# A change to a kernel

A Trainium2 kernel in Tile for eight cores. Each change is traced through the code before it is run; then its result is given, and at the end why.

## The inputs

From the reference program:

~~~python
kernel_name = 'mk_flamingo_gated_d1_seqx_r4_d47246'
~~~

The reference program's inputs, by name, type and shape, before any split over the cores:

~~~text
x: bfloat16 [4, 1024, 256]
ctx_1024: bfloat16 [4, 64, 256]
g_xattn: bfloat16 [1]
g_ffn: bfloat16 [1]
L0_xattn_Wq: bfloat16 [256, 256]
L0_xattn_Wk: bfloat16 [256, 256]
L0_xattn_Wv: bfloat16 [256, 256]
L0_xattn_gru_wih: bfloat16 [768, 256]
L0_xattn_gru_whh: bfloat16 [768, 256]
L0_xattn_gru_bih: bfloat16 [768]
L0_xattn_gru_bhh: bfloat16 [768]
L0_xattn_slot_norm_w: bfloat16 [256]
L0_xattn_input_norm_w: bfloat16 [256]
L0_ffn_gate_w: bfloat16 [16, 256]
L0_ffn_up_w: bfloat16 [16, 1024, 256]
L0_ffn_up_b: bfloat16 [16, 1024]
L0_ffn_gw: bfloat16 [16, 1024, 256]
L0_ffn_gb: bfloat16 [16, 1024]
L0_ffn_down_w: bfloat16 [16, 256, 1024]
L0_ffn_down_b: bfloat16 [16, 256]
L0_ffn_sh_gate_w: bfloat16 [512, 256]
L0_ffn_sh_up_w: bfloat16 [512, 256]
L0_ffn_sh_down_w: bfloat16 [256, 512]
~~~

## The kernel

This version passes the check below. Parts that the changes do not touch are left out, as marked.

~~~python
import concourse.bass as bass
import concourse.tile as tile
from concourse import mybir
BF = mybir.dt.bfloat16
F16 = mybir.dt.float16
F32 = mybir.dt.float32
U32 = mybir.dt.uint32
ALU = mybir.AluOpType
ACT = mybir.ActivationFunctionType
AX = mybir.AxisListType
ET = mybir.EngineType
RG = [list(range(8))]
CORES = ("core_a", "core_b", "hbm")
ROUNDS = 6
def input_shard_spec():
    return {
        "x": (None, CORES, None),
        "L0_ffn_up_w": (CORES, None, None),
        "L0_ffn_up_b": (CORES, None),
        "L0_ffn_gw": (CORES, None, None),
        "L0_ffn_gb": (CORES, None),
        "L0_ffn_down_w": (CORES, None, None),
        "L0_ffn_down_b": (CORES, None),
    }
def kernel(tc, ins, outs):
    nc = tc.nc
    hd = nc.dram_tensor("hd_rows", [4096, 256], F16)
    dd = [nc.dram_tensor(f"dd_rows{e}", [4096, 256], BF) for e in range(2)]
    with tc.sbuf_pool(name="cst", bufs=1) as P, tc.sbuf_pool(name="wk", bufs=2) as W, \
            tc.psum_pool(name="ps", bufs=1) as PS:
        with tc.manual_schedule(engines={ET.PE, ET.Activation, ET.DVE, ET.Pool, ET.SP}):
            body(tc, nc, ins, outs[0], hd, dd, P, W, PS)
def body(tc, nc, ins, out, hd, dd, P, W, PS):
    V, A, G, T, S = nc.vector, nc.scalar, nc.gpsimd, nc.tensor, nc.sync
    BUFS = {"r": 2, "z": 2, "hn": 2, "m": 1, "wt": 1}
    def ps(tag, shape, dt=F32):
        return PS.tile(shape, dt, tag=tag, name=f"ps_{tag}", bufs=BUFS[tag])
    def after(d, target, why):
        tc.add_manual_dep(d.ins, target.ins.name, mybir.DependencyInfo(
            mybir.DependencyClass.Sync, mybir.DependencyReason.DATA), reason=why)
    def rowsplit(ap):
        return ap.rearrange("(c p) f -> p c f", p=128)
    ctx_sb = P.tile([128, 2, 256], BF, name="ctx_sb")
    S.dma_start(out=ctx_sb[:], in_=ins["ctx_1024"][:, :, :].rearrange("(i j) m f -> (j m) i f", i=2))
    x_sb = P.tile([128, 4, 256], BF, name="x_sb")
    for i in range(2):
        S.dma_start(out=x_sb[:, 2 * i:2 * i + 2, :], in_=ins["x"][2 * i:2 * i + 2, :, :].rearrange("b p f -> p b f"))
    wk_sb = P.tile([128, 2, 256], BF, name="wk_sb")
    A.dma_start(out=wk_sb[:], in_=rowsplit(ins["L0_xattn_Wk"][:, :]))
    wq_sb = P.tile([128, 2, 256], BF, name="wq_sb")
    A.dma_start(out=wq_sb[:], in_=rowsplit(ins["L0_xattn_Wq"][:, :]))
    wih_sb = P.tile([128, 6, 256], BF, name="wih_sb")
    whh_sb = P.tile([128, 6, 256], BF, name="whh_sb")
    wv_sb = P.tile([128, 2, 256], BF, name="wv_sb")
    rows = P.tile([16, 128], BF, name="rows")
    S.dma_start(out=rows[0:2, :], in_=ins["L0_xattn_slot_norm_w"][:].rearrange("(c p) -> c p", p=128))
    S.dma_start(out=rows[2:4, :], in_=ins["L0_xattn_input_norm_w"][:].rearrange("(c p) -> c p", p=128))
    S.dma_start(out=rows[4:10, :], in_=ins["L0_xattn_gru_bih"][:].rearrange("(c p) -> c p", p=128))
    S.dma_start(out=rows[10:16, :], in_=ins["L0_xattn_gru_bhh"][:].rearrange("(c p) -> c p", p=128))
    S.dma_start(out=wv_sb[:], in_=rowsplit(ins["L0_xattn_Wv"][:, :]))
    S.dma_start(out=wih_sb[:], in_=rowsplit(ins["L0_xattn_gru_wih"][:, :]))
    S.dma_start(out=whh_sb[:], in_=rowsplit(ins["L0_xattn_gru_whh"][:, :]))
    bhn_row = P.tile([1, 256], BF, name="bhn_row")
    S.dma_start(out=bhn_row[:], in_=ins["L0_xattn_gru_bhh"][512:768].rearrange("(o f) -> o f", o=1))
    g_row = P.tile([1, 2], BF, name="g_row")
    S.dma_start(out=g_row[0:1, 0:1], in_=ins["g_xattn"][:].rearrange("(o f) -> o f", o=1))
    S.dma_start(out=g_row[0:1, 1:2], in_=ins["g_ffn"][:].rearrange("(o f) -> o f", o=1))
    gate_sb = P.tile([16, 256], BF, name="gate_sb")
    S.dma_start(out=gate_sb[:], in_=ins["L0_ffn_gate_w"][:, :])
    shg_sb = P.tile([128, 4, 256], BF, name="shg_sb")
    shu_sb = P.tile([128, 4, 256], BF, name="shu_sb")
    shd_sb = P.tile([128, 2, 512], BF, name="shd_sb")
    S.dma_start(out=shg_sb[:], in_=rowsplit(ins["L0_ffn_sh_gate_w"][:, :]))
    S.dma_start(out=shu_sb[:], in_=rowsplit(ins["L0_ffn_sh_up_w"][:, :]))
    rows2 = P.tile([32, 128], BF, name="rows2")
    db_row = P.tile([1, 2, 256], BF, name="db_row")
    raww = P.tile([128, 2, 2, 8, 256], BF, name="raww", tag="big0")
    upw, gww = raww[:, 0], raww[:, 1]
    dww = P.tile([128, 2, 2, 1024], BF, name="dww", tag="big2")
    wbf = P.tile([128, 512], BF, name="wbf")
    V.memset(wbf[:], 0.0)
    ones32 = P.tile([128, 128], F32, name="ones32")
    G.memset(ones32[:], 1.0)
    id32 = P.tile([128, 128], F32, name="id32")
    G.affine_select(out=id32[:], in_=ones32[:], compare_op=ALU.is_equal, fill=0.0, base=0,
                    pattern=[[-1, 128]], channel_multiplier=1)
    mhalf = P.tile([128, 8], F32, name="mhalf")
    G.memset(mhalf[:], -0.5)
    tiny = P.tile([128, 2], F32, name="tiny")
    V.memset(tiny[:], 0.0)
    A.activation(tiny[:, 0:1], tiny[:, 1:2], ACT.Tanh)
    onesc = P.tile([128, 1], F16, name="onesc")
    V.memset(onesc[:], 1.0)
    onesbf = P.tile([128, 128], BF, name="onesbf")
    V.memset(onesbf[:], 1.0)
    idbf = P.tile([128, 128], BF, name="idbf")
    V.tensor_copy(idbf[:], id32[:])
    id16 = P.tile([128, 128], F16, name="id16")
    V.tensor_copy(id16[:], id32[:])
    idh16 = P.tile([128, 128], F16, name="idh16")
    V.tensor_scalar(idh16[:], id32[:], 0.5, None, op0=ALU.mult)
    ones1 = P.tile([1, 512], BF, name="ones1")
    V.memset(ones1[:], 1.0)
    def keep_warm(n, tag="wt"):
        p = ps(tag, [128, 512])
        for _ in range(n):
            T.matmul(p[:], lhsT=wbf[:, 0:128], rhs=wbf[:], start=True, stop=True)
    keep_warm(7)
    xT = P.tile([128, 2, 512], BF, name="xT")
    pxT = ps("wt", [128, 8, 128], BF)
    for b in range(4):
        for c in range(2):
            T.transpose(pxT[:, 4 * c + b, :], x_sb[:, b, 128 * c:128 * (c + 1)], idbf[:])
    pr = ps("m", [128, 16], BF)
    T.transpose(pr[:], rows[:], idbf[0:16, 0:16])
    cols = P.tile([128, 16], F32, name="cols")
    A.copy(cols[:], pr[:])
    wslot16 = P.tile([128, 2], F32, name="wslot16")
    A.activation(wslot16[:], cols[:, 0:2], ACT.Copy, scale=0.0625)
    junk = P.tile([128, 256], BF, name="junk")
    cs = P.tile([128, 2], F32, name="cs")
    for i in range(2):
        V.scalar_tensor_tensor(junk[:], ctx_sb[:, i, :], 1.0, ctx_sb[:, i, :], op0=ALU.mult, op1=ALU.mult, accum_out=cs[:, i:i + 1])
    vc = P.tile([128, 2], F32, name="vc")
    V.tensor_scalar(vc[:], cs[:], 1.0 / 256, 1e-6, op0=ALU.mult, op1=ALU.add)
    cr = P.tile([128, 2], F32, name="cr")
    G.tensor_tensor(cr[:], vc[:], mhalf[:, 0:2], op=ALU.pow)
    st6 = P.tile([128, 4, 6], F32, name="st6")
    mv = P.tile([128, 4, 2], F32, name="mv")
# ... lines 130 to 133 left out
    vx5t = P.tile([128, 4], F32, name="vx5")
    vx5 = vx5t[:]
    V.tensor_scalar(vx5, mv[:, :, 1], 1e-5, None, op0=ALU.add)
    rstdt = P.tile([128, 4], F32, name="rstd")
    rstd = rstdt[:]
    G.tensor_tensor(rstd, vx5, mhalf[:, 0:4], op=ALU.pow)
    wihT = P.tile([128, 2, 768], BF, name="wihT")
    whhT = P.tile([128, 2, 768], BF, name="whhT")
    def gruT(src, c, tag):
        p = ps(tag, [128, 6, 128], BF)
        for q in range(6):
            T.transpose(p[:, q, :], src[:, q, 128 * c:128 * (c + 1)], idbf[:])
        return p[:].rearrange("p q f -> p (q f)")
    pn = P.tile([128, 2, 256], F16, name="pn")
    for i in range(2):
        A.activation(pn[:, i, :], ctx_sb[:, i, :], ACT.Identity, scale=cr[:, i:i + 1])
    gq = P.tile([128, 2, 256], F16, name="gq")
    pgq = []
    for c in range(2):
# ... lines 153 to 155 left out
        pgq.append(p)
    pp = [ps("r", [128, 256], F16) for c in range(2)]
    for c in range(2):
        for i in range(2):
            T.transpose(pp[c][:, 128 * i:128 * (i + 1)], pn[:, i, 128 * c:128 * (c + 1)], id16[:])
    for c in range(2):
        A.copy(gq[:, c, :], pgq[c][:])
    pnT = P.tile([128, 2, 256], F16, name="pnT")
    for c in range(2):
        A.activation(pnT[:, c, :], pp[c][:], ACT.Identity, scale=cols[:, 2 + c:3 + c])
    V.tensor_copy(xT[:].rearrange("p c f -> p (c f)"), pxT[:].rearrange("p q f -> p (q f)"))
    pwv = ps("hn", [128, 2, 256], BF)
    for c in range(2):
        for q in range(2):
            T.transpose(pwv[:, c, 128 * q:128 * (q + 1)], wv_sb[:, q, 128 * c:128 * (c + 1)], idbf[:])
    at = P.tile([128, 2, 256], F16, name="at")
    for c in range(2):
        p = ps("z", [128, 256])
        for j in range(2):
            T.matmul(p[:], lhsT=gq[:, j, 128 * c:128 * (c + 1)], rhs=pnT[:, j, :], start=j == 0, stop=j == 1)
        A.activation(at[:, c, :], p[:], ACT.Identity, scale=wslot16[:, c:c + 1])
    wvT = P.tile([128, 2, 256], BF, name="wvT")
    A.copy(wvT[:].rearrange("p c f -> p (c f)"), pwv[:].rearrange("p c f -> p (c f)"))
    pwih = [gruT(wih_sb, 0, "hn"), None]
    nmr = P.tile([128, 4], F32, name="nmr")
    V.scalar_tensor_tensor(nmr[:], mv[:, :, 0], -1.0, rstd, op0=ALU.mult, op1=ALU.mult)
    s0 = P.tile([128, 4, 256], F16, name="s0")
    for b in range(3):
        V.tensor_scalar(s0[:, b, :], x_sb[:, b, :], mv[:, b, 0:1], rstd[:, b:b + 1], op0=ALU.subtract, op1=ALU.mult)
    A.activation(s0[:, 3, :], x_sb[:, 3, :], ACT.Identity, bias=nmr[:, 3:4], scale=rstd[:, 3:4])
    ms0 = P.tile([128, 4], F32, name="ms0")
    V.tensor_mul(ms0[:], rstd, rstd)
    V.tensor_mul(ms0[:], ms0[:], mv[:, :, 1])
    V.tensor_scalar(ms0[:], ms0[:], 1e-6, None, op0=ALU.add)
    rs = W.tile([128, 4], F32, name="rs")
    G.tensor_tensor(rs[:], ms0[:], mhalf[:, 0:4], op=ALU.pow)
    VT = P.tile([128, 2, 256], F16, name="VT")
    pvt = ps("z", [128, 2, 256])
    for c in range(2):
        for j in range(2):
            T.matmul(pvt[:, c, :], lhsT=wvT[:, j, 128 * c:128 * (c + 1)], rhs=pnT[:, j, :], start=j == 0, stop=j == 1)
    sl0 = P.tile([128, 2, 512], F16, name="sl0")
    p0 = [ps("r", [128, 2, 256], F16) for q in range(2)]
    for b in range(4):
        for c in range(2):
            T.transpose(p0[b // 2][:, c, 128 * (b % 2):128 * (b % 2 + 1)], s0[:, b, 128 * c:128 * (c + 1)], id16[:])
    A.copy(sl0[:, :, 0:256], p0[0][:])
    V.tensor_copy(wihT[:, 0, :], pwih[0])
    A.copy(sl0[:, :, 256:512], p0[1][:])
    V.tensor_copy(VT[:].rearrange("p c f -> p (c f)"), pvt[:].rearrange("p c f -> p (c f)"))
    sl = sl0
    brz = P.tile([128, 4], F32, name="brz")
    tg = P.tile([128, 2], F32, name="tg")
    blkc = P.tile([128, 2], F32, name="blkc")
    G.memset(blkc[:], 0.0)
    G.memset(blkc[0:64, 0:1], 1.0)
    G.memset(blkc[64:128, 1:2], 1.0)
    m80 = P.tile([128, 8], F32, name="m80")
    G.memset(m80[:], -80.0)
    ablk = P.tile([128, 2, 2, 128], F16, name="ablk")
    G.memset(ablk[:], 0.0)
    vp = P.tile([128, 2, 768], F16, name="vp")
    def zero_piece(k):
        e, i = k // 4, k % 4
        return S.dma_start(out=dd[e][1024 * i:1024 * (i + 1), :].rearrange("(p k a) f -> p k (a f)", p=128, k=4),
                           in_=wbf[:].unsqueeze(1).to_broadcast([128, 4, 512]))
    shgT = P.tile([128, 2, 512], BF, name="shgT")
    shuT = P.tile([128, 2, 512], BF, name="shuT")
    shdT = P.tile([128, 4, 256], BF, name="shdT")
    upT = P.tile([128, 2, 2, 1024], BF, name="upT")
    gwT = P.tile([128, 2, 2, 1024], BF, name="gwT")
    dwT = P.tile([128, 2, 8, 256], BF, name="dwT")
    def filler(name, tag="wt"):
        p = ps(tag, [128, 8, 128], BF)
        flat = p[:].rearrange("p q f -> p (q f)")
        if name in ("shg", "shu"):
            src, dst = (shg_sb, shgT) if name == "shg" else (shu_sb, shuT)
            for c in range(2):
                for q in range(4):
                    T.transpose(p[:, 4 * c + q, :], src[:, q, 128 * c:128 * (c + 1)], idbf[:])
            d = dst[:].rearrange("p c f -> p (c f)")
        elif name == "shd":
            for f in range(4):
                for q in range(2):
                    T.transpose(p[:, 2 * f + q, :], shd_sb[:, q, 128 * f:128 * (f + 1)], idbf[:])
            d = shdT[:].rearrange("p f d -> p (f d)")
        else:
# ... lines 243 to 254 left out
    def values(i):
        for n0, n1 in ((0, 512), (512, 768)):
            p = ps("r" if n0 == 0 else "z", [128, 512])
            for j in range(2):
                T.matmul(p[:, 0:n1 - n0], lhsT=VT[:, j, 128 * i:128 * (i + 1)], rhs=wihT[:, j, n0:n1], start=j == 0, stop=j == 1)
            (V.tensor_copy if i == 0 else A.copy)(vp[:, i, n0:n1], p[:, 0:n1 - n0])
    gw18 = P.tile([128, 2, 18], BF, name="gw18")
    gsq = P.tile([128, 2, 16], BF, name="gsq")
    ax = P.tile([128, 4, 18], F32, name="ax")
    wsum = P.tile([128, 16], F32, name="wsum")
    nrm = P.tile([128, 16], F32, name="nrm")
    lsend = P.tile([128, 8, 10], F32, name="lsend")
    def gate_weights():
        pgt = ps("wt", [128, 2, 16], BF)
        for c in range(2):
            T.transpose(pgt[:, c, :], gate_sb[:, 128 * c:128 * (c + 1)], idbf[0:16, 0:16])
        G.memset(gw18[:, :, 16:18], 1.0 / 256)
        V.tensor_copy(gw18[:, :, 0:16], pgt[:])
        V.scalar_tensor_tensor(gsq[:], gw18[:, :, 0:16], 1.01, gw18[:, :, 0:16], op0=ALU.mult, op1=ALU.mult)
    nsq = P.tile([128, 18], F32, name="nsq")
    def gate_sums():
        pq = ps("z", [128, 6, 18])
        for b in range(4):
            for c in range(2):
                T.matmul(pq[:, b, :], lhsT=xT[:, c, 128 * b:128 * (b + 1)], rhs=gw18[:, c, :], start=c == 0, stop=c == 1)
        for c in range(2):
            T.matmul(pq[:, 4, :], lhsT=onesbf[:], rhs=gw18[:, c, :], start=c == 0, stop=c == 1)
        for c in range(2):
            T.matmul(pq[:, 5, 0:16], lhsT=onesbf[:], rhs=gsq[:, c, :], start=c == 0, stop=c == 1)
        T.matmul(pq[:, 5, 16:18], lhsT=ones1[0:1, 0:128], rhs=g_row[:], start=True, stop=True)
        V.tensor_copy(ax[:], pq[:, 0:4, :])
        V.tensor_copy(wsum[:], pq[:, 4, 0:16])
        V.tensor_scalar(nsq[:], pq[:, 5, :], 1e-30, None, op0=ALU.add)
        A.activation(tg[:], nsq[:, 16:18], ACT.Tanh)
    def gate_norms():
        phalf = P.tile([128, 16], F32, name="phalf")
        G.memset(phalf[:], 0.5)
        G.tensor_tensor(nrm[:], nsq[:, 0:16], phalf[:], op=ALU.pow)
        G.tensor_copy(lsend[:, :, 8:10], nrm[:].rearrange("p (s e) -> p s e", e=2))
    FILL = {
        0: [None, None, None, None, "shg"],
        1: ["shu", "shd", ("u", 0, 0), ("u", 0, 1), ("g", 0, 0)],
        2: [("g", 0, 1), ("d", 0, 0), ("d", 0, 1), ("u", 1, 0), ("u", 1, 1)],
        3: [("g", 1, 0), ("g", 1, 1), ("d", 1, 0), ("d", 1, 1)],
    }
    def fill(it, k):
        if FILL[it][k] is None:
            return lambda: None
        return filler(FILL[it][k])
    sq = None
    rc = {}
    for it in range(3):
        pm = ps("m", [128, 512])
        psc = pm[:, 0:256].rearrange("p (b m) -> p b m", b=4)
        if it > 0:
# ... lines 310 to 313 left out
            ms = W.tile([128, 4], F32, name="ms")
            V.tensor_scalar(ms[:], pm[:, 256:260], 1.0 / 256, 1e-6, op0=ALU.mult, op1=ALU.add)
            rs = W.tile([128, 4], F32, name="rs")
            G.tensor_tensor(rs[:], ms[:], mhalf[:, 0:4], op=ALU.pow)
        for b in range(4):
            for c in range(2):
                T.matmul(psc[:, b, :], lhsT=sl[:, c, 128 * b:128 * (b + 1)], rhs=at[:, c, 64 * b:64 * (b + 1)], start=c == 0, stop=c == 1)
        def hid(tag, f0, c, bias):
            p = ps(tag, [128, 512])
            for j in range(2):
                T.matmul(p[:], lhsT=whhT[:, j, f0 + 128 * c:f0 + 128 * (c + 1)], rhs=sl[:, j, :], start=j == 0, stop=j == 1 and not bias)
            if bias:
                T.matmul(p[:], lhsT=bhn_row[0:1, 128 * c:128 * (c + 1)], rhs=ones1[:], start=False, stop=True)
            return p
        if it == 0:
            pwih[1] = gruT(wih_sb, 1, "hn")
            A.copy(wihT[:, 1, :], pwih[1])
            pwhh = [gruT(whh_sb, c, "hn" if c == 0 else "wt") for c in range(2)]
        else:
            if it == 1:
                gate_sums()
            else:
                routing_consts_a(rc, P, V, id32)
            gr = [hid("r", 0, c, False) for c in range(2)]
            e1 = fill(it, 1)
            e1()
        sc = W.tile([128, 4, 64], F32, name="sc")
        pt = []
        for i in range(2):
            V.tensor_mul(sc[:, 2 * i:2 * i + 2], psc[:, 2 * i:2 * i + 2], rs[:, 2 * i:2 * i + 2].unsqueeze(2).to_broadcast([128, 2, 64]))
        for i in range(2):
            p = ps("m" if i == 0 else "z", [128, 128])
            T.transpose(p[:], sc[:, 2 * i:2 * i + 2, :].rearrange("p b m -> p (b m)"), id32[:])
            pt.append(p)
        st = W.tile([128, 4], F32, name="st")
        ex = W.tile([128, 2, 128], F16, name="ex")
# ... lines 350 to 353 left out
        ev = W.tile([128, 8, 4], F32, name="ev")
        with tc.collective(replica_groups=RG, shared_outs=[ev[:]], sems=1) as cc:
            (sem,) = cc.sems
            inc = cc.remote_dma_broadcast_einops(ev[:], st[:], remote_sem=sem, repeat="R p f -> S p R f")
            cc.wait_inc(sem, inc, acquire=[ev[:]])
        e3 = lambda: None
        if it == 0:
            A.copy(whhT[:, 0, :], pwhh[0])
            V.tensor_copy(whhT[:, 1, :], pwhh[1])
            values(0)
            values(1)
# ... lines 365 to 369 left out
        else:
            if it == 1:
                routing_consts_pool(rc, P, G, ones32)
                gate_norms()
            else:
                routing_consts_b(rc, P, V, id32)
            e2_ = fill(it, 2)
            e2_()
            gn = [hid("hn", 512, c, True) for c in range(2)]
            e3 = fill(it, 3)
            gz = [hid("z", 256, c, False) for c in range(2)]
        dl = W.tile([128, 2, 8], F32, name="dl")
        for i in range(2):
            cmb = V.scalar_tensor_tensor(dl[:, i, :], ev[:, :, i], st[:, i:i + 1], m80[:], op0=ALU.subtract, op1=ALU.max)
        xe = W.tile([128, 2, 8], F32, name="xe")
        A.activation(xe[:], dl[:], ACT.Exp, scale=-1.0)
        e3()
        zs = W.tile([128, 2, 8], F32, name="zs")
        zt = W.tile([128, 2], F32, name="zt")
        for i in range(2):
            V.scalar_tensor_tensor(zs[:, i, :], xe[:, i, :], 1.0, ev[:, :, 2 + i], op0=ALU.mult, op1=ALU.mult, accum_out=zt[:, i:i + 1])
        zi = W.tile([128, 2], F32, name="zi")
        V.reciprocal(zi[:], zt[:])
        fc = W.tile([128, 2, 2], F16, name="fc")
        V.scalar_tensor_tensor(fc[:], zi[:].unsqueeze(2).to_broadcast([128, 2, 2]), 1024.0, blkc[:].unsqueeze(1).to_broadcast([128, 2, 2]), op0=ALU.mult, op1=ALU.mult)
        e2 = W.tile([128, 2, 128], F16, name="e2")
        for i in range(2):
            V.tensor_scalar(e2[:, i, :], ex[:, i, :], zi[:, i:i + 1], 1024.0, op0=ALU.mult, op1=ALU.mult)
        pu_ = ps("m", [128, 512])
        for i in range(2):
            T.matmul(pu_[:, 2 * i:2 * i + 2], lhsT=ex[:, i, :], rhs=fc[:, i, :], start=True, stop=True)
        if it == 0:
            gn.append(hid("hn", 512, 0, True))
        else:
            fill(it, 4)()
        ra = W.tile([128, 4], F32, name="ra")
        V.tensor_scalar(ra[:], pu_[:, 0:4], 1024e-6, None, op0=ALU.add)
        ri = W.tile([128, 4], F16, name="ri")
        with nc.allow_low_precision(reason="fp16 normaliser feeds an fp16 matmul"):
            V.reciprocal(ri[:], ra[:])
        rb = W.tile([128, 4, 64], F16, name="rb")
        V.tensor_copy(rb[:], ri[:].unsqueeze(2).to_broadcast([128, 4, 64]))
        pR = pu_[:, 256:512].rearrange("p (i t) -> p i t", i=2)
        for i in range(2):
            T.matmul(pR[:, i, :], lhsT=rb[:, 2 * i:2 * i + 2, :].rearrange("p j m -> p (j m)"), rhs=id16[:], start=True, stop=True)
        if it == 0:
            gn.append(hid("hn", 512, 1, True))
        for j in range(2):
            V.tensor_mul(ablk[64 * j:64 * (j + 1), :, j, :], e2[64 * j:64 * (j + 1)], pR[64 * j:64 * (j + 1)])
        def gx(p, f0, first):
            for i in range(2):
                T.matmul(p[:, 256 * i:256 * (i + 1)], lhsT=vp[:, i, f0:f0 + 128], rhs=ablk[:, i].rearrange("p j t -> p (j t)"),
                         start=first and i == 0, stop=True, skip_group_check=True)
# ... lines 423 to 443 left out
        def act(name, p, func, bias, scale):
            t = W.tile([128, 512], F16, name=name, bufs=1)
            A.activation(t[:], p[:], func, bias=bias, scale=scale)
            return t
        for c in range(2):
            gx(gr[c], 128 * c, False)
        if it == 0:
            gz = [hid("z", 256, c, False) for c in range(2)]
        for c in range(2):
            gx(gz[c], 256 + 128 * c, False)
        tr = [act(f"tr{c}", gr[c], ACT.Tanh, brz[:, c:c + 1], 0.5) for c in range(2)]
        px_, u = [], []
        for c in range(2):
# ... lines 457 to 459 left out
        for c in range(2):
            t = W.tile([128, 512], F16, name=f"u{c}", bufs=1)
# ... lines 462 to 464 left out
        for c in range(2):
            tz = act(f"tz{c}", gz[c], ACT.Tanh, brz[:, 2 + c:3 + c], 0.5)
            n_.append(act(f"n{c}", px_[c], ACT.Tanh, cols[:, 8 + c:9 + c], 1.0))
            wc = W.tile([128, 512], F16, name=f"wc{c}", bufs=1)
# ... lines 469 to 471 left out
        nsl = W.tile([128, 2, 512], F16, name="sl")
        sq = W.tile([128, 2, 512], F16, name="sq", bufs=1)
        if it == 2:
            xs = W.tile([128, 2, 512], F16, name="xs", bufs=1)
        for c in range(2):
            zc = W.tile([128, 512], F16, name=f"zc{c}", bufs=1)
# ... lines 478 to 485 left out
            else:
                V.tensor_mul(sq[:, 1, :], nsl[:, 1, :], nsl[:, 1, :])
                if it == 2:
                    V.tensor_mul(xs[:, 1, :], nsl[:, 1, :], sl0[:, 1, :])
        if it == 2:
            A.activation(tiny[:, 0:1], tiny[:, 1:2], ACT.Silu)
        if it == 0:
            fill(0, 4)()
        fill(it + 1, 0)()
        sl = nsl
        if it == 1:
            sg2 = P.tile([128, 4], F32, name="sg2")
# ... lines 498 to 507 left out
    pf = ps("hn", [128, 4, 256], F16)
# ... lines 509 to 513 left out
    q = P.tile([128, 4, 20], F32, name="q")
    V.tensor_copy(q[:, :, 16:20], pq[:, :, 16:20])
    v1 = P.tile([128, 4], F32, name="v1")
    V.tensor_mul(v1[:], q[:, :, 16], q[:, :, 16])
    v3 = P.tile([128, 4], F32, name="v3")
    V.scalar_tensor_tensor(v3[:], q[:, :, 19], 1.0 / 256, sg2[:], op0=ALU.mult, op1=ALU.mult)
    v2 = P.tile([128, 4], F32, name="v2")
    V.scalar_tensor_tensor(v2[:], q[:, :, 18], 1.0 / 256, v1[:], op0=ALU.mult, op1=ALU.subtract)
    v4 = P.tile([128, 4], F32, name="v4")
    V.scalar_tensor_tensor(v4[:], v2[:], tg[:, 0:1], v3[:], op0=ALU.mult, op1=ALU.add)
    v5 = P.tile([128, 4], F32, name="v5")
    V.scalar_tensor_tensor(v5[:], v4[:], tg[:, 0:1], vx5, op0=ALU.mult, op1=ALU.add)
    v6 = P.tile([128, 4], F32, name="v6")
    V.tensor_scalar(v6[:], v5[:], 1e-5, None, op0=ALU.max)
    r1 = P.tile([128, 4], F32, name="r1")
    G.tensor_tensor(r1[:], v6[:], mhalf[:, 0:4], op=ALU.pow)
    rl = P.tile([128, 4, 17], F32, name="rl")
    V.scalar_tensor_tensor(rl[:], pq[:, :, 0:17], tg[:, 0:1], ax[:, :, 0:17], op0=ALU.mult, op1=ALU.add)
    mw = P.tile([128, 4, 16], F32, name="mw")
    V.tensor_mul(mw[:], rl[:, :, 16:17].to_broadcast([128, 4, 16]), wsum[:].unsqueeze(1).to_broadcast([128, 4, 16]))
    V.tensor_sub(mw[:], rl[:, :, 0:16], mw[:])
    x1 = P.tile([128, 4, 256], F32, name="x1")
# ... lines 536 to 539 left out
    L = P.tile([128, 8, 10], F32, name="L")
# ... lines 541 to 544 left out
    nm1 = P.tile([128, 4], F32, name="nm1")
    V.scalar_tensor_tensor(nm1[:], rl[:, :, 16], -1.0, r1[:], op0=ALU.mult, op1=ALU.mult)
    h16 = P.tile([128, 4, 256], F16, name="h16")
# ... lines 548 to 552 left out
    for b in range(4):
        lx = W.tile([128, 8, 2, 8], F32, name="lx")
        V.tensor_copy(lx[:], L[:, :, 2 * b:2 * b + 2].unsqueeze(3).to_broadcast([128, 8, 2, 8]))
        T.transpose(plr[b // 2][:, b % 2, :], lx[:].rearrange("p r e j -> p (r e j)"), id32[:])
    lrt = P.tile([128, 512], F32, name="lrt")
# ... lines 558 to 566 left out
    nj = P.tile([128, 2], F32, name="nj")
    nP = P.tile([128, 1], F32, name="nP")
    V.scalar_tensor_tensor(nj[:], em32[:], 16.02, L[:, 0, 8:10], op0=ALU.mult, op1=ALU.mult, accum_out=nP[:])
    stp = P.tile([128, ROUNDS], F32, name="stp")
    V.tensor_scalar(stp[:], c17[:], nP[:, 0:1], None, op0=ALU.mult)
    nstp = P.tile([128, ROUNDS], F32, name="nstp")
    V.tensor_scalar(nstp[:], stp[:], -1.0, None, op0=ALU.mult)
    jD = P.tile([128, ROUNDS], F32, name="jD")
    V.tensor_scalar(jD[:], stp[:], jst0[:, 0:1], None, op0=ALU.mult)
    jA = P.tile([128, ROUNDS], F32, name="jA")
    V.scalar_tensor_tensor(jA[:], stp[:], -8.0, jD[:], op0=ALU.mult, op1=ALU.subtract)
    lo = P.tile([128, 1], F32, name="lo0")
    V.tensor_scalar(lo[:], nP[:], -1.0, None, op0=ALU.mult)
    nlo = nP
    tD = W.tile([128, 1], F32, name="tD")
    tA = W.tile([128, 1], F32, name="tA")
# ... lines 583 to 585 left out
    scr = P.tile([128, 512], F16, name="scr")
    scrA = P.tile([128, 512], BF, name="scrA")
    hT16 = P.tile([128, 2, 512], F16, name="hT16")
    acs = P.tile([128, 4, 512], BF, name="acs")
    x2 = P.tile([128, 4, 256], F32, name="x2")
    pend = []
    def hT_mm():
        pT = ps("hn", [128, 2, 512], F16)
        for c in range(2):
            for b in range(4):
                T.transpose(pT[:, c, 128 * b:128 * (b + 1)], h16[:, b, 128 * c:128 * (c + 1)], id16[:])
        def rest():
            A.copy(hT16[:].rearrange("p c f -> p (c f)"), pT[:].rearrange("p c f -> p (c f)"))
        return rest
    def shared_mm(f):
# ... lines 601 to 605 left out
        def rest():
            sg_ = W.tile([128, 512], F16, name="silu")
            A.activation(sg_[:], pgg[:], ACT.Silu)
            su_ = W.tile([128, 512], F16, name="shup")
            A.copy(su_[:], pu[:])
            G.tensor_mul(acs[:, f, :], su_[:], sg_[:])
        return rest
    pend.append(hT_mm())
    for r in range(ROUNDS):
        ca = W.tile([128, 1], F32, name="ca")
# ... lines 616 to 619 left out
        cd = W.tile([128, 1], F32, name="cd")
# ... lines 621 to 623 left out
        if r < ROUNDS - 1:
            lD = W.tile([128, 1], F32, name="lD")
            V.tensor_scalar(lD[:], jD[:, r + 1:r + 2], lo[:, 0:1], None, op0=ALU.add)
            lA = W.tile([128, 1], F32, name="lA")
            V.tensor_scalar(lA[:], lo[:], -1.0, jA[:, r + 1:r + 2], op0=ALU.mult, op1=ALU.add)
        c16 = W.tile([128, 16], F16, name="c16")
# ... lines 630 to 634 left out
        k16 = W.tile([128, 16], F32, name="k16")
        kk = W.tile([128, 1], F32, name="kk")
        V.tensor_scalar(k16[:], pc[:], 511.5, None, op0=ALU.is_ge, op1=ALU.add, accum_out=kk[:])
        if r < ROUNDS - 1:
            tA = W.tile([128, 1], F32, name="tA")
            V.scalar_tensor_tensor(tA[:], kk[:], nstp[:, r:r + 1], lA[:], op0=ALU.mult, op1=ALU.add)
            tD = W.tile([128, 1], F32, name="tD")
            V.scalar_tensor_tensor(tD[:], kk[:], stp[:, r:r + 1], lD[:], op0=ALU.mult, op1=ALU.add)
        nl = W.tile([128, 1], F32, name="nl")
        V.scalar_tensor_tensor(nl[:], kk[:], stp[:, r:r + 1], lo[:], op0=ALU.mult, op1=ALU.add)
        lo = nl
    lsel = P.tile([128, 2], F32, name="lsel")
# ... lines 647 to 650 left out
    msk = P.tile([128, 2, 32], F16, name="msk")
    vals = P.tile([128, 2, 66], F16, name="vals")
    nvals = P.tile([128, 2, 66], F16, name="nvals")
    V.tensor_copy(vals[:, :, 32:64].rearrange("p e (r b) -> p e r b", r=8), Lv)
    V.tensor_copy(vals[:, :, 64], pidx[:].to_broadcast([128, 2]))
    thr2 = P.tile([128, 2], F32, name="thr2")
# ... lines 657 to 663 left out
    base = P.tile([128, 2], F32, name="base")
    V.tensor_copy(base[:], pb[:])
    endp = P.tile([128, 2], F32, name="endp")
# ... lines 667 to 670 left out
    pvs = []
    fill(3, 3)()
    for e in range(2):
        gb_ = W.tile([128, 512], F16, name="geb")
        ge_ = W.tile([128, 512], F16, name="gee")
# ... lines 676 to 681 left out
        rr = W.tile([128, 4], F32, name="rr")
        V.tensor_sub(rr[:], scst[:], pv[:, :, 65])
        cm = W.tile([128, 4, 32], F32, name="cm")
        V.tensor_tensor(cm[:], pv[:, :, 0:32], rr[:].unsqueeze(2).to_broadcast([128, 4, 32]), op=ALU.is_le)
        tt = P.tile([128, 4], F32, name=f"tt{e}")
        V.tensor_reduce(tt[:], cm[:], axis=AX.X, op=ALU.add)
        ix = P.tile([128, 4], U32, name=f"ix{e}")
# ... lines 689 to 691 left out
        g = P.tile([128, 4, 256], F16, name=f"xg{e}")
# ... lines 693 to 697 left out
        p = ps("hn", [128, 256])
# ... lines 699 to 701 left out
    for e in range(2):
        pv, tt = pvs[e]
        cq = W.tile([128, 4, 32], F32, name="cq")
        V.tensor_tensor(cq[:], it32[:].unsqueeze(1).to_broadcast([128, 4, 32]), tt[:].unsqueeze(2).to_broadcast([128, 4, 32]), op=ALU.is_equal)
        V.tensor_mul(cq[:], cq[:], pv[:, :, 32:64])
        sl_ = W.tile([128, 4], F32, name="sl_")
        V.tensor_reduce(sl_[:], cq[:], axis=AX.X, op=ALU.add)
        sc_ = P.tile([128, 4], F32, name=f"sc_{e}")
# ... lines 710 to 714 left out
    cols2 = P.tile([128, 32], F32, name="cols2")
    V.tensor_copy(cols2[:], pr2[:])
    acb = P.tile([128, 2, 8, 512], BF, name="acb", tag="big1")
    def gathered(e):
        px = [ps("hn", [128, 512], F16) for _ in range(2)]
        xgT = P.tile([128, 2, 512], F16, name=f"xgT{e}")
        for s in range(4):
            for c in range(2):
                T.transpose(px[c][:, 128 * s:128 * (s + 1)], xg[e][:, s, 128 * c:128 * (c + 1)], id16[:])
        V.tensor_copy(xgT[:, 0, :], px[0][:])
        A.copy(xgT[:, 1, :], px[1][:])
        return xgT
    def chunk(e, f, xgT):
        pu, pgg = ps("r", [128, 512]), ps("z", [128, 512])
        for j in range(2):
            T.matmul(pgg[:], lhsT=gwT[:, e, j, 128 * f:128 * (f + 1)], rhs=xgT[:, j, :], start=j == 0, stop=j == 1)
        for j in range(2):
            T.matmul(pu[:], lhsT=upT[:, e, j, 128 * f:128 * (f + 1)], rhs=xgT[:, j, :], start=j == 0, stop=j == 1)
        sg_ = W.tile([128, 512], F16, name="silu")
        A.activation(sg_[:], pgg[:], ACT.Silu, bias=cols2[:, 16 + 8 * e + f:17 + 8 * e + f])
        V.scalar_tensor_tensor(acb[:, e, f, :], pu[:], cols2[:, 8 * e + f:8 * e + f + 1], sg_[:], op0=ALU.add, op1=ALU.mult)
    sep = P.tile([128, 8], F32, name="sep")
    def down(e):
        scat = []
        for s in range(4):
            p = ps("hn", [128, 256])
# ... lines 741 to 743 left out
            y = P.tile([128, 256], BF, name=f"y{e}{s}")
# ... lines 745 to 755 left out
    p0t = P.tile([128, 8, 4, 256], BF, name="part0", tag="big0")
    p1t = P.tile([128, 4, 8, 256], BF, name="part1", tag="big2")
# ... lines 758 to 778 left out
    fin = P.tile([128, 4, 256], BF, name="fin")
    allt = P.tile([128, 4, 8, 256], BF, name="allf", tag="big1")
# ... lines 781 to 795 left out
def routing_consts_pool(rc, P, G, ones32):
    pidx = P.tile([128, 1], F32, name="pidx")
    G.iota(pidx[:], pattern=[[0, 1]], base=0, channel_multiplier=1, allow_small_or_imprecise_dtypes=True)
    it512 = P.tile([128, 512], F16, name="it512")
    G.iota(it512[:], pattern=[[1, 512]], base=0, channel_multiplier=0, allow_small_or_imprecise_dtypes=True)
    it32 = P.tile([128, 32], F32, name="it32")
    G.iota(it32[:], pattern=[[1, 32]], base=0, channel_multiplier=0, allow_small_or_imprecise_dtypes=True)
    scst = P.tile([128, 4], F32, name="scst")
    G.iota(scst[:], pattern=[[128, 4]], base=0, channel_multiplier=1, allow_small_or_imprecise_dtypes=True)
    ustr = P.tile([128, 128], F16, name="ustr")
    G.affine_select(out=ustr[:], in_=ones32[:], compare_op=ALU.is_gt, fill=0.0, base=0, pattern=[[1, 128]], channel_multiplier=-1)
    c17 = P.tile([128, ROUNDS], F32, name="c17")
    for r in range(ROUNDS):
        G.memset(c17[:, r:r + 1], 2.0 * 17.0 ** -(r + 1))
    crow = P.tile([1, 16], BF, name="crow")
    G.memset(crow[0:1, 0:8], 0.0)
    G.memset(crow[0:1, 8:16], 2048.0)
    one32 = P.tile([128, 32], F16, name="one32")
    G.memset(one32[:], 1.0)
    rc["pool"] = pidx, it512, it32, scst, ustr, c17, crow, one32
def routing_consts_a(rc, P, V, id32):
    jm32 = P.tile([128, 8], F32, name="jm32")
    V.tensor_reduce(jm32[:], id32[:].rearrange("p (q j) -> p j q", j=8), axis=AX.X, op=ALU.add)
    jmh = P.tile([128, 8], F32, name="jmh")
    V.tensor_scalar(jmh[:], jm32[:], 0.5, None, op0=ALU.mult)
    em32 = P.tile([128, 2], F32, name="em32")
    V.tensor_reduce(em32[:], id32[:].rearrange("p (r e j) -> p e r j", e=2, j=8), axis=AX.XY, op=ALU.add)
    rc["a"] = jm32, jmh, em32
def routing_consts_b(rc, P, V, id32):
    jm32, jmh, em32 = rc["a"]
    it32 = rc["pool"][2]
    j1 = P.tile([128, 1], F32, name="j1")
    jt = P.tile([128, 8], F32, name="jt")
    V.tensor_mul(jt[:], jm32[:], it32[:, 0:8])
    V.tensor_reduce(j1[:], jt[:], axis=AX.X, op=ALU.add)
    V.tensor_scalar(j1[:], j1[:], 1.0, None, op0=ALU.add)
    emat = P.tile([128, 8, 2, 8], F16, name="emat")
    V.tensor_copy(emat[:], em32[:].unsqueeze(1).unsqueeze(3).to_broadcast([128, 8, 2, 8]))
    esel = P.tile([128, 2], F32, name="esel")
    V.tensor_copy(esel[:, 0:1], id32[:, 0:1])
    V.tensor_copy(esel[:, 1:2], id32[:, 8:9])
    rc["b"] = j1, emat, esel
~~~

## The check

Each version is built for the chip and then run in the instruction-level simulator with its race detector on. The run must end, and the outputs must be finite and agree with the reference within bounds. A version can fail by a data race, a semaphore race, a deadlock, NaN or inf, wrong values, a read of memory that it has not written, or a refusal by the build. The simulator fills memory that was never written with NaN and refuses most reads of bytes that still belong to an earlier tile. Tile gives a tile its slot at its first write; tiles of one tag take their slots in the order in which the code first writes them, while other ready work may be reordered; a deadlock over slots is found when the kernel is built.

## Change 1, to the kernel above

~~~diff
--- before.py
+++ after.py
@@ -1,3 +1,4 @@
+import math
 import concourse.bass as bass
 import concourse.tile as tile
 from concourse import mybir
@@ -52,14 +53,15 @@
     wih_sb = P.tile([128, 6, 256], BF, name="wih_sb")
     whh_sb = P.tile([128, 6, 256], BF, name="whh_sb")
     wv_sb = P.tile([128, 2, 256], BF, name="wv_sb")
-    rows = P.tile([16, 128], BF, name="rows")
+    rows = P.tile([4, 128], BF, name="rows")
+    rowsb = P.tile([12, 128], BF, name="rowsb")
     S.dma_start(out=rows[0:2, :], in_=ins["L0_xattn_slot_norm_w"][:].rearrange("(c p) -> c p", p=128))
     S.dma_start(out=rows[2:4, :], in_=ins["L0_xattn_input_norm_w"][:].rearrange("(c p) -> c p", p=128))
-    S.dma_start(out=rows[4:10, :], in_=ins["L0_xattn_gru_bih"][:].rearrange("(c p) -> c p", p=128))
-    S.dma_start(out=rows[10:16, :], in_=ins["L0_xattn_gru_bhh"][:].rearrange("(c p) -> c p", p=128))
     S.dma_start(out=wv_sb[:], in_=rowsplit(ins["L0_xattn_Wv"][:, :]))
     S.dma_start(out=wih_sb[:], in_=rowsplit(ins["L0_xattn_gru_wih"][:, :]))
     S.dma_start(out=whh_sb[:], in_=rowsplit(ins["L0_xattn_gru_whh"][:, :]))
+    S.dma_start(out=rowsb[0:6, :], in_=ins["L0_xattn_gru_bih"][:].rearrange("(c p) -> c p", p=128))
+    S.dma_start(out=rowsb[6:12, :], in_=ins["L0_xattn_gru_bhh"][:].rearrange("(c p) -> c p", p=128))
     bhn_row = P.tile([1, 256], BF, name="bhn_row")
     S.dma_start(out=bhn_row[:], in_=ins["L0_xattn_gru_bhh"][512:768].rearrange("(o f) -> o f", o=1))
     g_row = P.tile([1, 2], BF, name="g_row")
@@ -106,17 +108,6 @@
         for _ in range(n):
             T.matmul(p[:], lhsT=wbf[:, 0:128], rhs=wbf[:], start=True, stop=True)
     keep_warm(7)
-    xT = P.tile([128, 2, 512], BF, name="xT")
-    pxT = ps("wt", [128, 8, 128], BF)
-    for b in range(4):
-        for c in range(2):
-            T.transpose(pxT[:, 4 * c + b, :], x_sb[:, b, 128 * c:128 * (c + 1)], idbf[:])
-    pr = ps("m", [128, 16], BF)
-    T.transpose(pr[:], rows[:], idbf[0:16, 0:16])
-    cols = P.tile([128, 16], F32, name="cols")
-    A.copy(cols[:], pr[:])
-    wslot16 = P.tile([128, 2], F32, name="wslot16")
-    A.activation(wslot16[:], cols[:, 0:2], ACT.Copy, scale=0.0625)
     junk = P.tile([128, 256], BF, name="junk")
     cs = P.tile([128, 2], F32, name="cs")
     for i in range(2):
@@ -148,70 +139,71 @@
     for i in range(2):
         A.activation(pn[:, i, :], ctx_sb[:, i, :], ACT.Identity, scale=cr[:, i:i + 1])
     gq = P.tile([128, 2, 256], F16, name="gq")
-    pgq = []
     for c in range(2):
         p = ps("z", [128, 256])
         for j in range(2):
             T.matmul(p[:], lhsT=wk_sb[:, j, 128 * c:128 * (c + 1)], rhs=wq_sb[:, j, :], start=j == 0, stop=j == 1)
-        pgq.append(p)
+        V.tensor_copy(gq[:, c, :], p[:])
+    cols = P.tile([128, 16], F32, name="cols")
+    wslot16 = P.tile([128, 2], F32, name="wslot16")
+    pr = ps("m", [128, 4], BF)
+    T.transpose(pr[:], rows[:], idbf[0:4, 0:4])
     pp = [ps("r", [128, 256], F16) for c in range(2)]
     for c in range(2):
         for i in range(2):
             T.transpose(pp[c][:, 128 * i:128 * (i + 1)], pn[:, i, 128 * c:128 * (c + 1)], id16[:])
-    for c in range(2):
-        A.copy(gq[:, c, :], pgq[c][:])
+    A.copy(cols[:, 0:4], pr[:])
+    A.activation(wslot16[:], cols[:, 0:2], ACT.Copy, scale=0.0625)
     pnT = P.tile([128, 2, 256], F16, name="pnT")
     for c in range(2):
         A.activation(pnT[:, c, :], pp[c][:], ACT.Identity, scale=cols[:, 2 + c:3 + c])
-    V.tensor_copy(xT[:].rearrange("p c f -> p (c f)"), pxT[:].rearrange("p q f -> p (q f)"))
-    pwv = ps("hn", [128, 2, 256], BF)
+    pwv = ps("wt", [128, 2, 256], BF)
     for c in range(2):
         for q in range(2):
             T.transpose(pwv[:, c, 128 * q:128 * (q + 1)], wv_sb[:, q, 128 * c:128 * (c + 1)], idbf[:])
+    wvT = P.tile([128, 2, 256], BF, name="wvT")
+    A.copy(wvT[:].rearrange("p c f -> p (c f)"), pwv[:].rearrange("p c f -> p (c f)"))
     at = P.tile([128, 2, 256], F16, name="at")
     for c in range(2):
         p = ps("z", [128, 256])
         for j in range(2):
             T.matmul(p[:], lhsT=gq[:, j, 128 * c:128 * (c + 1)], rhs=pnT[:, j, :], start=j == 0, stop=j == 1)
         A.activation(at[:, c, :], p[:], ACT.Identity, scale=wslot16[:, c:c + 1])
-    wvT = P.tile([128, 2, 256], BF, name="wvT")
-    A.copy(wvT[:].rearrange("p c f -> p (c f)"), pwv[:].rearrange("p c f -> p (c f)"))
-    pwih = [gruT(wih_sb, 0, "hn"), None]
-    nmr = P.tile([128, 4], F32, name="nmr")
-    V.scalar_tensor_tensor(nmr[:], mv[:, :, 0], -1.0, rstd, op0=ALU.mult, op1=ALU.mult)
     s0 = P.tile([128, 4, 256], F16, name="s0")
-    for b in range(3):
+    for b in range(4):
         V.tensor_scalar(s0[:, b, :], x_sb[:, b, :], mv[:, b, 0:1], rstd[:, b:b + 1], op0=ALU.subtract, op1=ALU.mult)
-    A.activation(s0[:, 3, :], x_sb[:, 3, :], ACT.Identity, bias=nmr[:, 3:4], scale=rstd[:, 3:4])
     ms0 = P.tile([128, 4], F32, name="ms0")
-    V.tensor_mul(ms0[:], rstd, rstd)
-    V.tensor_mul(ms0[:], ms0[:], mv[:, :, 1])
-    V.tensor_scalar(ms0[:], ms0[:], 1e-6, None, op0=ALU.add)
+    G.tensor_mul(ms0[:], rstd, rstd)
+    G.tensor_mul(ms0[:], ms0[:], mv[:, :, 1])
+    G.tensor_scalar(ms0[:], ms0[:], 1e-6, None, op0=ALU.add)
     rs = W.tile([128, 4], F32, name="rs")
     G.tensor_tensor(rs[:], ms0[:], mhalf[:, 0:4], op=ALU.pow)
+    sl0 = P.tile([128, 2, 512], F16, name="sl0")
+    p0 = [ps("r", [128, 2, 256], F16) for q in range(2)]
+    for b in range(2):
+        for c in range(2):
+            T.transpose(p0[0][:, c, 128 * b:128 * (b + 1)], s0[:, b, 128 * c:128 * (c + 1)], id16[:])
+    pwih = [gruT(wih_sb, 0, "hn")]
+    for b in range(2):
+        for c in range(2):
+            T.transpose(p0[1][:, c, 128 * b:128 * (b + 1)], s0[:, 2 + b, 128 * c:128 * (c + 1)], id16[:])
     VT = P.tile([128, 2, 256], F16, name="VT")
     pvt = ps("z", [128, 2, 256])
     for c in range(2):
         for j in range(2):
             T.matmul(pvt[:, c, :], lhsT=wvT[:, j, 128 * c:128 * (c + 1)], rhs=pnT[:, j, :], start=j == 0, stop=j == 1)
-    sl0 = P.tile([128, 2, 512], F16, name="sl0")
-    p0 = [ps("r", [128, 2, 256], F16) for q in range(2)]
-    for b in range(4):
-        for c in range(2):
-            T.transpose(p0[b // 2][:, c, 128 * (b % 2):128 * (b % 2 + 1)], s0[:, b, 128 * c:128 * (c + 1)], id16[:])
     A.copy(sl0[:, :, 0:256], p0[0][:])
-    V.tensor_copy(wihT[:, 0, :], pwih[0])
-    A.copy(sl0[:, :, 256:512], p0[1][:])
-    V.tensor_copy(VT[:].rearrange("p c f -> p (c f)"), pvt[:].rearrange("p c f -> p (c f)"))
+    V.tensor_copy(sl0[:, :, 256:512], p0[1][:])
+    A.copy(VT[:].rearrange("p c f -> p (c f)"), pvt[:].rearrange("p c f -> p (c f)"))
+    A.copy(wihT[:, 0, :], pwih[0])
+    xT = P.tile([128, 2, 512], BF, name="xT")
     sl = sl0
     brz = P.tile([128, 4], F32, name="brz")
     tg = P.tile([128, 2], F32, name="tg")
-    blkc = P.tile([128, 2], F32, name="blkc")
-    G.memset(blkc[:], 0.0)
-    G.memset(blkc[0:64, 0:1], 1.0)
-    G.memset(blkc[64:128, 1:2], 1.0)
-    m80 = P.tile([128, 8], F32, name="m80")
-    G.memset(m80[:], -80.0)
+    zh = P.tile([128, 2, 2], F16, name="zh")
+    G.memset(zh[:], 0.0)
+    eps4 = P.tile([1, 4], F32, name="eps4")
+    G.memset(eps4[:], 1024e-6)
     ablk = P.tile([128, 2, 2, 128], F16, name="ablk")
     G.memset(ablk[:], 0.0)
     vp = P.tile([128, 2, 768], F16, name="vp")
@@ -234,6 +226,11 @@
                 for q in range(4):
                     T.transpose(p[:, 4 * c + q, :], src[:, q, 128 * c:128 * (c + 1)], idbf[:])
             d = dst[:].rearrange("p c f -> p (c f)")
+        elif name == "xT":
+            for c in range(2):
+                for b in range(4):
+                    T.transpose(p[:, 4 * c + b, :], x_sb[:, b, 128 * c:128 * (c + 1)], idbf[:])
+            d = xT[:].rearrange("p c f -> p (c f)")
         elif name == "shd":
             for f in range(4):
                 for q in range(2):
@@ -292,10 +289,10 @@
         G.tensor_tensor(nrm[:], nsq[:, 0:16], phalf[:], op=ALU.pow)
         G.tensor_copy(lsend[:, :, 8:10], nrm[:].rearrange("p (s e) -> p s e", e=2))
     FILL = {
-        0: [None, None, None, None, "shg"],
-        1: ["shu", "shd", ("u", 0, 0), ("u", 0, 1), ("g", 0, 0)],
-        2: [("g", 0, 1), ("d", 0, 0), ("d", 0, 1), ("u", 1, 0), ("u", 1, 1)],
-        3: [("g", 1, 0), ("g", 1, 1), ("d", 1, 0), ("d", 1, 1)],
+        0: [None, None, None, None, "xT"],
+        1: ["shg", "shu", "shd", ("u", 0, 0), ("u", 0, 1)],
+        2: [("g", 0, 0), ("g", 0, 1), ("d", 0, 0), ("d", 0, 1), ("u", 1, 0)],
+        3: [("u", 1, 1), ("g", 1, 0), ("g", 1, 1), ("d", 1, 0), ("d", 1, 1)],
     }
     def fill(it, k):
         if FILL[it][k] is None:
@@ -326,21 +323,21 @@
                 T.matmul(p[:], lhsT=bhn_row[0:1, 128 * c:128 * (c + 1)], rhs=ones1[:], start=False, stop=True)
             return p
         if it == 0:
-            pwih[1] = gruT(wih_sb, 1, "hn")
-            A.copy(wihT[:, 1, :], pwih[1])
-            pwhh = [gruT(whh_sb, c, "hn" if c == 0 else "wt") for c in range(2)]
+            pwih.append(gruT(wih_sb, 1, "hn"))
+            prb = ps("wt", [128, 12], BF)
+            T.transpose(prb[:], rowsb[:], idbf[0:12, 0:12])
         else:
             if it == 1:
                 gate_sums()
             else:
                 routing_consts_a(rc, P, V, id32)
-            gr = [hid("r", 0, c, False) for c in range(2)]
-            e1 = fill(it, 1)
-            e1()
+            gr = [hid("r", 0, 0, False)]
         sc = W.tile([128, 4, 64], F32, name="sc")
         pt = []
         for i in range(2):
             V.tensor_mul(sc[:, 2 * i:2 * i + 2], psc[:, 2 * i:2 * i + 2], rs[:, 2 * i:2 * i + 2].unsqueeze(2).to_broadcast([128, 2, 64]))
+        if it == 0:
+            V.tensor_copy(wihT[:, 1, :], pwih[1])
         for i in range(2):
             p = ps("m" if i == 0 else "z", [128, 128])
             T.transpose(p[:], sc[:, 2 * i:2 * i + 2, :].rearrange("p b m -> p (b m)"), id32[:])
@@ -356,10 +353,14 @@
             (sem,) = cc.sems
             inc = cc.remote_dma_broadcast_einops(ev[:], st[:], remote_sem=sem, repeat="R p f -> S p R f")
             cc.wait_inc(sem, inc, acquire=[ev[:]])
-        e3 = lambda: None
+        stb = W.tile([128, 2], F32, name="stb")
+        V.tensor_scalar(stb[:], st[:, 0:2], -10.0 * math.log(2.0), None, op0=ALU.add)
+        e1 = e2_ = e3 = lambda: None
         if it == 0:
+            pwhh = [gruT(whh_sb, c, "hn") for c in range(2)]
             A.copy(whhT[:, 0, :], pwhh[0])
             V.tensor_copy(whhT[:, 1, :], pwhh[1])
+            V.tensor_copy(cols[:, 4:16], prb[:])
             values(0)
             values(1)
             gate_weights()
@@ -373,47 +374,47 @@
                 gate_norms()
             else:
                 routing_consts_b(rc, P, V, id32)
+            gr.append(hid("r", 0, 1, False))
+            e1 = fill(it, 1)
+            e1()
+            gn = [hid("hn", 512, 0, True)]
+        pu_ = ps("m", [128, 512])
+        T.matmul(pu_[:, 0:4], lhsT=ones32[0:1, :], rhs=eps4[:], start=True, stop=False, skip_group_check=True)
+        xe = W.tile([128, 2, 8], F32, name="xe")
+        for i in range(2):
+            cmb = A.activation(xe[:, i, :], ev[:, :, i], ACT.Exp, bias=stb[:, i:i + 1], scale=-1.0)
+        if it > 0:
             e2_ = fill(it, 2)
             e2_()
-            gn = [hid("hn", 512, c, True) for c in range(2)]
-            e3 = fill(it, 3)
-            gz = [hid("z", 256, c, False) for c in range(2)]
-        dl = W.tile([128, 2, 8], F32, name="dl")
-        for i in range(2):
-            cmb = V.scalar_tensor_tensor(dl[:, i, :], ev[:, :, i], st[:, i:i + 1], m80[:], op0=ALU.subtract, op1=ALU.max)
-        xe = W.tile([128, 2, 8], F32, name="xe")
-        A.activation(xe[:], dl[:], ACT.Exp, scale=-1.0)
-        e3()
+            gn.append(hid("hn", 512, 1, True))
         zs = W.tile([128, 2, 8], F32, name="zs")
         zt = W.tile([128, 2], F32, name="zt")
         for i in range(2):
-            V.scalar_tensor_tensor(zs[:, i, :], xe[:, i, :], 1.0, ev[:, :, 2 + i], op0=ALU.mult, op1=ALU.mult, accum_out=zt[:, i:i + 1])
+            V.scalar_tensor_tensor(zs[:, i, :], xe[:, i, :], 1e30, ev[:, :, 2 + i], op0=ALU.min, op1=ALU.mult, accum_out=zt[:, i:i + 1])
         zi = W.tile([128, 2], F32, name="zi")
+        with nc.allow_low_precision(reason="fp16 weights of an fp16 matmul"):
+            for j in range(2):
+                V.reciprocal(zh[64 * j:64 * (j + 1), :, j], zt[64 * j:64 * (j + 1), :])
         V.reciprocal(zi[:], zt[:])
-        fc = W.tile([128, 2, 2], F16, name="fc")
-        V.scalar_tensor_tensor(fc[:], zi[:].unsqueeze(2).to_broadcast([128, 2, 2]), 1024.0, blkc[:].unsqueeze(1).to_broadcast([128, 2, 2]), op0=ALU.mult, op1=ALU.mult)
         e2 = W.tile([128, 2, 128], F16, name="e2")
         for i in range(2):
-            V.tensor_scalar(e2[:, i, :], ex[:, i, :], zi[:, i:i + 1], 1024.0, op0=ALU.mult, op1=ALU.mult)
-        pu_ = ps("m", [128, 512])
-        for i in range(2):
-            T.matmul(pu_[:, 2 * i:2 * i + 2], lhsT=ex[:, i, :], rhs=fc[:, i, :], start=True, stop=True)
+            V.tensor_scalar(e2[:, i, :], ex[:, i, :], zi[:, i:i + 1], None, op0=ALU.mult)
+        for i in range(2):
+            T.matmul(pu_[:, 2 * i:2 * i + 2], lhsT=ex[:, i, :], rhs=zh[:, i, :], start=False, stop=True, skip_group_check=True)
+        rb = W.tile([128, 4, 64], F16, name="rb")
+        with nc.allow_low_precision(reason="fp16 normaliser feeds an fp16 matmul"):
+            V.reciprocal(rb[:], pu_[:, 0:4].unsqueeze(2).to_broadcast([128, 4, 64]))
         if it == 0:
             gn.append(hid("hn", 512, 0, True))
         else:
-            fill(it, 4)()
-        ra = W.tile([128, 4], F32, name="ra")
-        V.tensor_scalar(ra[:], pu_[:, 0:4], 1024e-6, None, op0=ALU.add)
-        ri = W.tile([128, 4], F16, name="ri")
-        with nc.allow_low_precision(reason="fp16 normaliser feeds an fp16 matmul"):
-            V.reciprocal(ri[:], ra[:])
-        rb = W.tile([128, 4, 64], F16, name="rb")
-        V.tensor_copy(rb[:], ri[:].unsqueeze(2).to_broadcast([128, 4, 64]))
+            gz = [hid("z", 256, 0, False)]
         pR = pu_[:, 256:512].rearrange("p (i t) -> p i t", i=2)
         for i in range(2):
             T.matmul(pR[:, i, :], lhsT=rb[:, 2 * i:2 * i + 2, :].rearrange("p j m -> p (j m)"), rhs=id16[:], start=True, stop=True)
         if it == 0:
             gn.append(hid("hn", 512, 1, True))
+        else:
+            gz.append(hid("z", 256, 1, False))
         for j in range(2):
             V.tensor_mul(ablk[64 * j:64 * (j + 1), :, j, :], e2[64 * j:64 * (j + 1)], pR[64 * j:64 * (j + 1)])
         def gx(p, f0, first):
@@ -449,6 +450,8 @@
             gx(gr[c], 128 * c, False)
         if it == 0:
             gz = [hid("z", 256, c, False) for c in range(2)]
+        else:
+            e3 = fill(it, 3)
         for c in range(2):
             gx(gz[c], 256 + 128 * c, False)
         tr = [act(f"tr{c}", gr[c], ACT.Tanh, brz[:, c:c + 1], 0.5) for c in range(2)]
@@ -489,8 +492,8 @@
                     V.tensor_mul(xs[:, 1, :], nsl[:, 1, :], sl0[:, 1, :])
         if it == 2:
             A.activation(tiny[:, 0:1], tiny[:, 1:2], ACT.Silu)
-        if it == 0:
-            fill(0, 4)()
+        e3()
+        fill(it, 4)()
         fill(it + 1, 0)()
         sl = nsl
         if it == 1:
@@ -670,6 +673,7 @@
     idx, scor, xg = [], [], []
     pvs = []
     fill(3, 3)()
+    fill(3, 4)()
     for e in range(2):
         gb_ = W.tile([128, 512], F16, name="geb")
         ge_ = W.tile([128, 512], F16, name="gee")
~~~

### Trace

1. The diff, hunk by hunk.
- `import math`, used for `stb`.
- `rows` becomes [4,128]; the GRU biases go to `rowsb` [12,128], loaded after `whh_sb`.
- The early `pxT`, `pr`, `cols` and `wslot16` block leaves.
- `gq` is copied on V; `pr` is now [128,4] in tag m; `pwv` moves from hn to wt; `nmr` goes; `s0` is all on V; `ms0` moves to Pool; the `p0`, `pwih`, `pvt` order changes.
- `blkc` and `m80` become `zh` (F16 [128,2,2]) and `eps4` (F32 [1,4]).
- `filler` gains "xT"; FILL shifts by one entry, and row 3 has five.
- In the loop: `prb` in wt, both `pwhh` in hn, `stb`, `xe` directly from `ev` on A, `pu_` opened by an epsilon matmul, `zh`, and `rb` straight from PSUM.
- `e3` and `fill(it, 4)` are drained at the end of an iteration; `fill(3, 4)` is added.

2. Bias columns. `rowsb[0:6]` holds bih and `rowsb[6:12]` bhh. The transpose with `idbf[0:12, 0:12]` gives [128,12], and `V.tensor_copy(cols[:, 4:16], prb[:])` puts bih at 4..9 and bhh at 10..15, as before. `cols[:, 8+c]` is still the n part of bih. `cols[:, 0:4]` is written by A before `wslot16` and `pnT` read it. The lines that write `brz` are left out; those right after `values(1)` come after the copy. Both transpose outputs have even lengths (4 and 12), so the paired 2-byte write rule in the Trainium skill's "PSUM — Partial Sum Buffer" page holds.

3. Can the setup lock up over slots, with the engine orders fixed by `manual_schedule`?
- z: gq0, gq1, at0, at1, pvt on slots 0,1,0,1,0. at0 needs the V copy of gq0; pvt needs A's `at` activation of c=0. Both stand earlier in their queues.
- r: pp0, pp1, then p0[0], p0[1], which need the `pnT` activations.
- wt: keep_warm has no reader, then pwv, read by A's `wvT` copy ahead of `at`.
- hn: only pwih[0].
PE reaches p0 after `at`; V writes `s0` after the gq copies, which need only wk and wq. No edge points backwards.

4. Iteration 0. m holds pm, then pt[0] once the `sc` products have read it. hn: pwih[0] slot 0, pwih[1] slot 1, pwhh[0] waits for `A.copy(wihT[:, 0, :], pwih[0])`, pwhh[1] for `V.tensor_copy(wihT[:, 1, :], pwih[1])`. That V copy comes after `sc` and before the pwhh transposes on PE, so it does not wait on them. gn0 and gn1 then need the whhT copies, traced before. wt: prb is read by V before `gate_weights` asks for wt. Closed by that copy's position.

5. Who writes `xT` before `gate_sums` reads it? `fill(0, 4)()` at the end of iteration 0 transposes eight blocks in layout `4 * c + b` and copies 1024 elements per partition. `gate_sums` runs in iteration 1. The final copy in `filler` is left out; `d` has the same size as for "shd" or "shg", so the printed lines give no mismatch.

6. FILL coverage: shg, shu, shd, four u, four g, four d, and xT, 16 entries, each once. Iterations 1 and 2 call indices 1, 2, 3, 4, and `fill(it + 1, 0)` takes the next row's first; row 3 index 0 follows iteration 2; `fill(3, 3)` and the new `fill(3, 4)` are printed. Calls 1 and 2 of row 3 lie in lines left out. `upT`, `gwT` and `dwT` are first read later in `chunk` and `down`. The last reads of `raww` and `dww` stay ahead of `part0` and `part1` in code, so big0 and big2 are not taken early.

7. Does the late `e3()` block wt? In iteration 1, wt carries e1 (drained at once), e2_ (drained at once), then e3, opened between the `gx` of gr and of gz and drained after `nsl`. No printed tile takes wt in between; the next is `fill(it, 4)`, after `e3()`. The tag of `px_` is left out; its place after `tr`, which reads both r banks, fits r but does not prove it. A wt there would make PE wait on a copy behind its own consumer. This is a residual risk only.

8. Other PSUM tags at it = 1. r: gr0 early, gr1 after the collective, on slots that the earlier activations release. z: pq, pt[1], gz0, gz1; gz0 needs the V copies in `gate_sums`, gz1 the readers of pt[1], both traced earlier. PE issues gz0 after the zh matmuls, which wait on V; V's `rb` needs only those matmuls. No cycle.

9. The accumulation in `pu_`. The epsilon matmul has start=True over columns 0:4: K = 1, 1.0 × 1024e-6. The two zh matmuls use start=False on 0:2 and 2:4. By the PSUM page the bits of those columns are set, so they add. Could `pR`, start=True in the same bank, spoil them? It clears bits, not data, and it waits for `rb`, which has already read 0:4. The second pR start touches other columns, and nothing accumulates there afterwards. fp32 `ones32[0:1, :]` and `eps4` both start at partition 0; each matmul's own pair has one dtype.

10. The arithmetic. The old xe was exp(-max(ev - st, -80)). The new one is exp(-ev + st - 10 ln 2), the same divided by 1024 where the clamp is idle. zt is then 1/1024 of before, so `zi` already contains the factor 1024 and `e2` drops it. `zh[64j:64j+64, :, j]` takes 1/zt, and the Pool memset leaves the other half zero, which is what `blkc` did. `rb` is 1/(sum + 1024e-6), as ra and ri gave. For large gaps the exponential could reach inf before `min` with 1e30; that needs a gap near 99, far from scores of normalised rows scaled by 0.0625. If st carries negated maxima, as the signs suggest, a core's own term keeps zt near 1/1024 or above, so 1/zt fits fp16. The lines that write st are left out.

11. `ev` now has its first reader on A and its second on V; both follow `acquire=[ev[:]]` as tile reads. Does a peer overwrite a slot early? Slot 0 is reused at it = 2, and a peer sends then only after receiving this core's it = 1 `st`, which descends through `zs` from both reads of it = 0. Closed by data flow. `cmb` is now an A instruction; its users are left out.

12. Legality. Pool's `G.tensor_mul` and `G.tensor_scalar` read only SBUF (`rstd`, `mv`). `V.reciprocal` with a broadcast input has one PSUM source and an SBUF output, inside the low-precision context. `zt` and `zh` slices start at partitions 0 or 64 together. `nmr`, `m80`, `blkc`, `dl`, `fc`, `ra` and `ri` have no printed reader left.

13. Forecast. No printed line gives a fault. The riskiest new access is the zh accumulation onto the epsilon in the shared bank, closed by `start=False` after the start=True matmul on the same columns and by `rb` ahead of `pR`. The left-out tag of `px_` is the main remaining doubt. A pass is expected.

Verdict before the run: it passes the check (chance of passing: 80 in 100).

### Result

The version passed the check.

## Why change 1 passed

A near version failed with a data race:

~~~text
concourse.bass_interp.WorkerRaceCondition: Worker process crashed during simulation: 1 (exit code 1), 2 (exit code 1), 3 (exit code 1), 4 (exit code 1), 5 (exit code 1), 6 (exit code 1), 7 (exit code 1), 8 (exit code 1)
[cut]
~~~

From that version to this one:

~~~diff
--- before.py
+++ after.py
@@ -201,4 +201,6 @@
     brz = P.tile([128, 4], F32, name="brz")
     tg = P.tile([128, 2], F32, name="tg")
+    zh = P.tile([128, 2, 2], F16, name="zh")
+    G.memset(zh[:], 0.0)
     eps4 = P.tile([1, 4], F32, name="eps4")
     G.memset(eps4[:], 1024e-6)
@@ -390,8 +392,8 @@
         for i in range(2):
             V.scalar_tensor_tensor(zs[:, i, :], xe[:, i, :], 1e30, ev[:, :, 2 + i], op0=ALU.min, op1=ALU.mult, accum_out=zt[:, i:i + 1])
-        zh = W.tile([128, 2], F16, name="zh")
         zi = W.tile([128, 2], F32, name="zi")
         with nc.allow_low_precision(reason="fp16 weights of an fp16 matmul"):
-            V.reciprocal(zh[:], zt[:])
+            for j in range(2):
+                V.reciprocal(zh[64 * j:64 * (j + 1), :, j], zt[64 * j:64 * (j + 1), :])
         V.reciprocal(zi[:], zt[:])
         e2 = W.tile([128, 2, 128], F16, name="e2")
@@ -399,7 +401,5 @@
             V.tensor_scalar(e2[:, i, :], ex[:, i, :], zi[:, i:i + 1], None, op0=ALU.mult)
         for i in range(2):
-            for j in range(2):
-                T.matmul(pu_[:, 2 * i + j:2 * i + j + 1], lhsT=ex[64 * j:64 * (j + 1), i, :], rhs=zh[64 * j:64 * (j + 1), i:i + 1],
-                         start=False, stop=True, skip_group_check=True)
+            T.matmul(pu_[:, 2 * i:2 * i + 2], lhsT=ex[:, i, :], rhs=zh[:, i, :], start=False, stop=True, skip_group_check=True)
         rb = W.tile([128, 4, 64], F16, name="rb")
         with nc.allow_low_precision(reason="fp16 normaliser feeds an fp16 matmul"):
~~~

The place where this could most easily have broken is the row-sum accumulation into `pu_`. It holds because `T.matmul(pu_[:, 2 * i:2 * i + 2], lhsT=ex[:, i, :], rhs=zh[:, i, :], ...)` contracts over all 128 partitions. The zeros from `G.memset(zh[:], 0.0)` keep the two 64-row halves apart, so no half-array matmul is needed. The one-row epsilon matmul before it uses array rows that the full-height matmul also uses.

The near version took the halves separately: `lhsT=ex[64 * j:64 * (j + 1), i, :]`, K = 64, starting at partition 0 for j = 0 and 64 for j = 1, each writing one column of the same `pu_` bank. These are different row tiles. The Trainium skill's page "PSUM — Partial Sum Buffer" says different row tiles may not access one bank at the same time and that software must synchronise them; TensorE queue order does not provide that here. The page decides the case. The race message is cut and names no pair. Likely it is j = 0 against j = 1. On a chip that page reports silently wrong sums at 1-2 columns per matmul; the near version was not run there.

The trace in hindsight. Step 9 decided it, but only in part: it closed the flags and the order before `pR`, and never asked which array rows write `pu_`. That the full-K form removes row tiles went unmentioned.

One false number, step 10: "that needs a gap near 99". fp32 exp overflows near 88.7; with 10 ln 2 = 6.93 the gap is about 95.7, and the 1e30 cap acts from about 76.

The pass settles for the simulator the doubts on left-out lines: the `filler` copy (step 5), `fill(3, 1)` and `fill(3, 2)` (step 6), the tag of `px_` (step 7, a guess), the `st` lines (step 10) and the users of `cmb` (step 11).

To carry over. When a change splits or merges matmuls that write one PSUM bank, list the operands' partition ranges: matmuls on disjoint row tiles of one tiling mode that write the same 32-partition quadrant of that bank need more than TensorE queue order, while zero-padding the small operand to full K avoids them.
